# End-of-run rebalancing across queues and engines: the next-to-last pair's row stores, the last pair's second-half ReLU, and an earlier prefetch of the final weights

A Trainium2 kernel in raw Bass, reviewed for correctness before it was run.

## The reference

~~~python
import numpy as np
import jax
import jax.numpy as jnp
def _softmax(x, axis=-1):
    return jax.nn.softmax(x, axis=axis)
def _gelu(x):
    return jax.nn.gelu(x, approximate=True)
def _silu(x):
    return jax.nn.silu(x)
def _sigmoid(x):
    return jax.nn.sigmoid(x)
def _layernorm(x, axis=-1, eps=1e-05):
    m = jnp.mean(x, axis=axis, keepdims=True)
    v = jnp.var(x, axis=axis, keepdims=True)
    return (x - m) / jnp.sqrt(v + eps)
def _scatter_add(tgt, idx, src, axis=0):
    return tgt.at[idx].add(src)
def _segment_sum(src, seg, n):
    return jax.ops.segment_sum(src, seg, n)
kernel_name = 'mk_vit_tower_cls_d1_tok_img1024_r4_43019d'
def setup_inputs(seed: int=0):
    np.random.seed(seed)
    _w = jnp.asarray
    def _rec_inputs():
        import jax
        import jax.numpy as jnp
        _rk = jax.random.key(seed)
        x = -0.00016672 + 0.999947 * jax.random.normal(jax.random.fold_in(_rk, 1), (64, 3, 224, 224), jnp.float32)
        cls_tok = 0.02 * jax.random.normal(jax.random.fold_in(_rk, 5), (1, 1, 256), jnp.float32)
        return (x, cls_tok)
    x, cls_tok = _rec_inputs()
    def _L0_tok_setup():
        import jax, jax.numpy as jnp
        import numpy as np
        P = 16
        DIM = 256
        CH = 3
        H = W_IMG = 96
        BATCH = 64
        PATCH_DIM = CH * P * P
        def positional_embedding(dim):
            d = dim // 2
            w = jnp.power(10000.0 * jnp.ones(d, dtype=jnp.float32), 2.0 * jnp.arange(d, dtype=jnp.float32) / d)
            sin = jnp.sin(w)
            cos = jnp.cos(w)
            return jnp.stack([sin, cos], axis=1).reshape(-1)
        key = jax.random.key(seed)
        k1, k2, k3 = jax.random.split(key, 3)
        x = jax.random.normal(k1, (BATCH, CH, H, W_IMG), dtype=jnp.float32)
        W = jax.random.normal(k2, (DIM, PATCH_DIM), dtype=jnp.float32) * (1.0 / np.sqrt(PATCH_DIM))
        b = jax.random.normal(k3, (DIM,), dtype=jnp.float32) * 0.02
        return {'x': x, 'W': W, 'b': b}
    _L0_tok_all = _L0_tok_setup()
    _L0_tok_in = {k: v for k, v in _L0_tok_all.items() if k in ('W', 'b')}
    del _L0_tok_all
    def _L0_attn_setup():
        import jax, jax.numpy as jnp
        import numpy as np
        NUM_HEADS = 16
        def _stablemax3_s(x):
            pos = 1.0 + x * (1.0 + 0.5 * x * (1.0 + x / 3.0))
            neg = 1.0 / (1.0 - x * (1.0 - 0.5 * x * (1.0 - x / 3.0)))
            return jnp.where(x >= 0, pos, neg)
        def stablemax3(logits, axis=-1):
            logits = logits - jnp.max(logits, axis=axis, keepdims=True)
            s = _stablemax3_s(logits)
            return s / jnp.sum(s, axis=axis, keepdims=True)
        key = jax.random.key(seed)
        k1, k2, k3 = jax.random.split(key, 3)
        B, S, D = (2, 512, 256)
        x = jax.random.normal(k1, (B, S, D), dtype=jnp.float32)
        w_qkv = jax.random.normal(k2, (3 * D, D), dtype=jnp.float32) * 0.02
        w_out = jax.random.normal(k3, (D, D), dtype=jnp.float32) * 0.02
        b_out = jnp.zeros((D,), dtype=jnp.float32)
        return {'x': x, 'w_qkv': w_qkv, 'w_out': w_out, 'b_out': b_out}
    _L0_attn_all = _L0_attn_setup()
    _L0_attn_in = {k: v for k, v in _L0_attn_all.items() if k in ('w_qkv', 'w_out', 'b_out')}
    del _L0_attn_all
    def _L0_ffn_setup():
        import jax, jax.numpy as jnp
        import numpy as np
        B, S, D, F, E = (4, 512, 256, 1024, 4)
        key = jax.random.key(seed)
        ks = jax.random.split(key, 8)
        sd = 1.0 / np.sqrt(D)
        sf = 1.0 / np.sqrt(F)
        return {'x': jax.random.normal(ks[0], (B, S, D), dtype=jnp.float32), 'W1': jax.random.uniform(ks[1], (E, D, F), jnp.float32, -sd, sd), 'b1': jax.random.uniform(ks[2], (E, F), jnp.float32, -sd, sd), 'W2': jax.random.uniform(ks[3], (E, F, D), jnp.float32, -sf, sf), 'b2': jax.random.uniform(ks[4], (E, D), jnp.float32, -sf, sf), 'Wu': jax.random.uniform(ks[5], (D, 1), jnp.float32, -sd, sd), 'bu': jax.random.uniform(ks[6], (1,), jnp.float32, -sd, sd)}
    _L0_ffn_all = _L0_ffn_setup()
    _L0_ffn_in = {k: v for k, v in _L0_ffn_all.items() if k in ('W1', 'b1', 'W2', 'b2', 'Wu', 'bu')}
    del _L0_ffn_all
    return {'x': x, 'cls_tok': cls_tok, 'L0_tok_W': _L0_tok_in['W'], 'L0_tok_b': _L0_tok_in['b'], 'L0_attn_w_qkv': _L0_attn_in['w_qkv'], 'L0_attn_w_out': _L0_attn_in['w_out'], 'L0_attn_b_out': _L0_attn_in['b_out'], 'L0_ffn_W1': _L0_ffn_in['W1'], 'L0_ffn_b1': _L0_ffn_in['b1'], 'L0_ffn_W2': _L0_ffn_in['W2'], 'L0_ffn_b2': _L0_ffn_in['b2'], 'L0_ffn_Wu': _L0_ffn_in['Wu'], 'L0_ffn_bu': _L0_ffn_in['bu']}
def reference(x, cls_tok, L0_tok_W, L0_tok_b, L0_attn_w_qkv, L0_attn_w_out, L0_attn_b_out, L0_ffn_W1, L0_ffn_b1, L0_ffn_W2, L0_ffn_b2, L0_ffn_Wu, L0_ffn_bu):
    import jax
    import jax.numpy as jnp
    def _L0_tok_ref(x, W, b):
        import jax, jax.numpy as jnp
        import numpy as np
        P = 16
        DIM = 256
        CH = 3
        H = W_IMG = 96
        BATCH = 64
        PATCH_DIM = CH * P * P
        def positional_embedding(dim):
            d = dim // 2
            w = jnp.power(10000.0 * jnp.ones(d, dtype=jnp.float32), 2.0 * jnp.arange(d, dtype=jnp.float32) / d)
            sin = jnp.sin(w)
            cos = jnp.cos(w)
            return jnp.stack([sin, cos], axis=1).reshape(-1)
        n, c, h_full, w_full = x.shape
        h, w = (h_full // P, w_full // P)
        patches = x.reshape(n, c, h, P, w, P)
        patches = patches.transpose(0, 2, 4, 3, 5, 1)
        patches = patches.reshape(n, h * w, P * P * c)
        y = jnp.einsum('npd,ed->npe', patches, W) + b
        pos = positional_embedding(DIM)
        return y + pos
    def _L0_attn_ref(x, w_qkv, w_out, b_out):
        import jax, jax.numpy as jnp
        import numpy as np
        NUM_HEADS = 16
        def _stablemax3_s(x):
            pos = 1.0 + x * (1.0 + 0.5 * x * (1.0 + x / 3.0))
            neg = 1.0 / (1.0 - x * (1.0 - 0.5 * x * (1.0 - x / 3.0)))
            return jnp.where(x >= 0, pos, neg)
        def stablemax3(logits, axis=-1):
            logits = logits - jnp.max(logits, axis=axis, keepdims=True)
            s = _stablemax3_s(logits)
            return s / jnp.sum(s, axis=axis, keepdims=True)
        B, S, D = x.shape
        H = NUM_HEADS
        hd = D // H
        scale = hd ** (-0.5)
        qkv = x @ w_qkv.T
        qkv = qkv.reshape(B, S, 3, H, hd)
        qkv = jnp.transpose(qkv, (2, 0, 3, 1, 4))
        q, k, v = (qkv[0], qkv[1], qkv[2])
        attn = jnp.einsum('bhsd,bhtd->bhst', q, k) * scale
        attn = stablemax3(attn, axis=-1)
        out = jnp.einsum('bhst,bhtd->bhsd', attn, v)
        out = jnp.transpose(out, (0, 2, 1, 3)).reshape(B, S, D)
        return out @ w_out.T + b_out
    def _L0_ffn_ref(x, W1, b1, W2, b2, Wu, bu):
        import jax, jax.numpy as jnp
        import numpy as np
        B, S, D, F, E = (4, 512, 256, 1024, 4)
        n_exp = W1.shape[0]
        seq = x.shape[1]
        u = jax.nn.sigmoid(jnp.einsum('bsd,do->bso', x, Wu) + bu)[..., 0]
        k = jnp.clip(jnp.ceil(u * n_exp), 1, n_exp).astype(jnp.int32)
        h = jax.nn.relu(jnp.einsum('bsd,edf->bsef', x, W1) + b1)
        y = jnp.einsum('bsef,efd->bsed', h, W2) + b2
        s_idx = jnp.arange(seq)
        out = jnp.zeros_like(x)
        for i in range(1, n_exp + 1):
            e_idx = (s_idx + i - 1) % n_exp
            y_i = jnp.take_along_axis(y, e_idx[None, :, None, None], axis=2)[:, :, 0, :]
            w = jnp.where(k >= i, u / i, 0.0)
            out = out + w[..., None] * y_i
        return out
    h = _L0_tok_ref(x, L0_tok_W, L0_tok_b)
    h = jnp.concatenate([jnp.broadcast_to(cls_tok, (h.shape[0], 1, h.shape[2])), h], axis=1)
    h = h + _L0_attn_ref(_layernorm(h, axis=-1), L0_attn_w_qkv, L0_attn_w_out, L0_attn_b_out)
    h = h + _L0_ffn_ref(_layernorm(h, axis=-1), L0_ffn_W1, L0_ffn_b1, L0_ffn_W2, L0_ffn_b2, L0_ffn_Wu, L0_ffn_bu)
    return h
_drawn_inputs = setup_inputs
def setup_inputs(seed=0):
    import zlib
    import numpy as np
    out = dict(_drawn_inputs(seed))
    spreads = {'L0_attn_b_out': (0.0, 0.1)}
    factors = {'cls_tok': 30.098, 'L0_tok_b': 3.385, 'L0_ffn_b1': 8.0, 'L0_ffn_b2': 6.837}
    for name, (base, spread) in spreads.items():
        noise = np.random.default_rng([zlib.crc32(name.encode()), seed]).standard_normal(out[name].shape)
        drawn = base * np.exp(spread * noise) if base else spread * noise
        out[name] = jnp.asarray(drawn.astype(out[name].dtype))
    for name, factor in factors.items():
        out[name] = (out[name] * factor).astype(out[name].dtype)
    return out
~~~

## The kernel before

This version passed the check below.

Parts that the change does not touch are left out, as marked.

~~~python
from contextlib import ExitStack
import concourse.bass as bass
from concourse import mybir
F32 = mybir.dt.float32
ACT = mybir.ActivationFunctionType
ALU = mybir.AluOpType
AX = mybir.AxisListType
P = 128
EPS = 1e-5
LN3 = 1.0986122886681098
def vit_block(nc, xT, cls_tok, w_tok, b_tok, pos, w_qk, w_v, w_o, b_o, w1, b1, w2, b2, wu, bu,
              ident_in, head_mask_in, class_mask_in, out):
    B, _, KT, SP_ = xT.shape
    D = w_tok.shape[2]
    DK = D // P
    H, HD = 16, D // 16
    S = SP_ - 1
    HB = SP_ // 2
    E, _, _, F = w1.shape
    FB = F // P
    PAIRS = B // 2
    N = 2 * S
    NPAD = N + 2
    NB = -(-N // 32)
    NROW = NB * 32
    GP = 200
    UNITS = E * FB
    rows_of = (HB, S - HB)
    LAST = PAIRS - 1
    RING, RING2, RINGT = 6, 8, 5
    with ExitStack() as ctx:
        def sb(name, shape):
            return ctx.enter_context(nc.sbuf_tensor(name, shape, F32))
        def sem(name):
            return ctx.enter_context(nc.semaphore(name))
# ... lines 36 to 68 left out
        rden = sb("rden", [P, S])
        h2 = sb("h2", [P, 2, DK, NROW])
        xn2 = sb("xn2", [P, 2, DK, N])
        carrier = sb("carrier", [P, 1])
# ... lines 73 to 81 left out
        yw = sb("yw", [P, DK, N])
        rows = sb("rows", [P, DK, NROW])
        w1_sums = nc.dram_tensor("w1_sums", (E, FB // 2, P, 4, P), F32, kind="Internal").ap()
        w2_sums = nc.dram_tensor("w2_sums", (E, 4, P, FB // 2 * P), F32, kind="Internal").ap()
        ps = ctx.enter_context(nc.psum_tensor("ps", [P, 8, 512], F32))
        U0, U1, Y0, Y1 = 4, 5, 6, 7
        HOMES = (dict(embed0=U0, embed1=U1, mean=Y0, var=Y1, q00=U0, k00=Y0, q10=U1, k10=Y1, q01=U0, k01=Y0, q11=U1, k11=Y1, v0=U0, v1=U1,
# ... lines 89 to 93 left out
        LOW_HOMES = ((U0, 0, U0, 0, U0, U0, U0, U0), (0,) * 8, (0,) * 8)
        HK = KT // 2
# ... lines 96 to 116 left out
        x_in = sem("x_in")
        rows_out = sem("rows_out")
        pool_const = sem("pool_const")
        prep = sem("prep")
# ... lines 121 to 189 left out
        u1_ready = sem("u1_ready")
        u2_ready = sem("u2_ready")
        r1_ready = sem("r1_ready")
        r2_ready = sem("r2_ready")
        t_ready = sem("t_ready")
        prod_done = sem("prod_done")
# ... lines 196 to 201 left out
        y_ready = sem("y_ready")
        rows_ready = sem("rows_ready")
        final_in = sem("final_in")
        final_done = sem("final_done")
# ... lines 206 to 210 left out
        def bank(piece, pair):
            return ps[:, home(piece, pair), :]
        def wait(eng, s, value):
            if value > 0:
                eng.wait_ge(s, value)
        def run_steps(step):
            for pair in range(-1, PAIRS + 2):
# ... lines 218 to 233 left out
        def hidden(c):
            first = c % RING * N
            return hT[:, first:first + N]
        def hidden2(c):
            first = RING * N + c % RING2 * N
            return hT[:, first:first + N]
# ... lines 240 to 242 left out
        COUPLES = FB // 2
        STEP = E * COUPLES
        PRODUCTS = 7
        def up_first(c):
            return ps[:, U0, c % 2 * S:(c % 2 + 1) * S]
        up_second = ps[:, U1, 0:N]
        down_both = ps[:, Y0, 0:N]
        emb_both = ps[:, HOMES[2]["embed"], 0:2 * (S - 1)]
        PLACES = {2: ((0, 0, 4),), 3: ((1, 0, 4),), 4: ((2, 0, 4),), 5: ((3, 0, 4),), 6: ((4, 0, 4),), 7: ((5, 0, 3),),
                  8: ((5, 3, 4), (6, 0, 1)), 9: ((6, 1, 4),)}
        def products_of(c, k):
            return at(c // COUPLES, PRODUCTS, k)
        def raw(e):
            return hT[:, e * FB * D:(e + 1) * FB * D].rearrange("p (h g m c) -> p h g m c", h=2, g=COUPLES, m=2)
        def raw1(e):
            return hT[:, e * FB * D:(e + 1) * FB * D].rearrange("p (k h g c) -> p k h g c", k=DK, h=2, g=COUPLES)
        CONSTS = 5
        LATE = 4 + E
        POOL_CONSTS = 9
        PREP = 4
        STORES = 4 * (DK + 1)
        LAST_STORES = 4 * DK * 2
        FINAL = PAIRS * E - 1
        final_a = x[:].rearrange("p a k s -> p (a k s)")[:, 0:2 * COUPLES * P].rearrange("p (i g c) -> p i g c", i=2, g=COUPLES)
        def final_y(m):
            return ps[:, m, 0:N]
        def store_last(eng, a, m):
            eng.wait_ge(rows_ready, LAST + 1 + m)
            to = out[LAST * N:(LAST + 1) * N, m * P + 32 * a:m * P + 32 * a + 32]
            full = (NB - 1) * 32
            eng.dma_start(to[0:full].rearrange("(j n) c -> n j c", n=32),
                          rows[32 * a:32 * a + 32, m, 0:full].rearrange("p (j c) -> p j c", c=32)).then_inc(rows_out, 16)
            eng.dma_start(to[full:N], rows[32 * a:32 * a + N - full, m, full:NROW]).then_inc(rows_out, 16)
        block = ctx.enter_context(nc.Block())
        @block.sync
        def _(sp):
            def load_x(f):
                if f == 2:
                    sp.wait_ge(emb_done, 2)
                if f > 2:
                    sp.wait_ge(emb7_done, at(f - 3, 5, 5))
                sp.dma_start(pixels(f)[:], xT[2 * f:2 * f + 2].rearrange("a p k s -> p a k s")).then_inc(x_in, 16)
            def store(t, a):
                sp.wait_ge(rows_ready, at(t, 1, 1))
                to = out[t * N:(t + 1) * N, :].rearrange("n (m a c) -> n a m c", m=DK, a=4)
                full = (NB - 1) * 32
                for m in range(DK):
                    sp.dma_start(to[0:full, a, m, :].rearrange("(j n) c -> n j c", n=32),
                                 rows[32 * a:32 * a + 32, m, 0:full].rearrange("p (j c) -> p j c", c=32)).then_inc(rows_out, 16)
                sp.dma_start(to[full:N, a], rows[32 * a:32 * a + N - full, :, full:NROW]).then_inc(rows_out, 16)
            def load_x_part(c):
                e, g = c // COUPLES % E, c % COUPLES
                wait(sp, up_first_done, 2 * c - 2)
                sp.dma_start(w1s[:, c % 2, 0], w1[e][:, 0, g * P:(g + 1) * P]).then_inc(wx_in[c % 2], 16)
                sp.dma_start(w1s[:, c % 2, 1], w1_sums[e, g, :, 0]).then_inc(wx_in[c % 2], 16)
            def load_z_part(c):
                e, g = c // COUPLES % E, c % COUPLES
                wait(sp, up_second_done, 2 * c - 2)
                sp.dma_start(w1s[:, c % 2, 2:4], w1[e][:, 1, :].rearrange("p (h g x) -> p h g x", h=2, g=COUPLES)[:, :, g]).then_inc(wz_in[c % 2], 16)
                sp.dma_start(w1s[:, c % 2, 4:7], w1_sums[e, g, :, 1:4]).then_inc(wz_in[c % 2], 16)
            def load_a(x, i):
                wait(sp, prod_done, at(x - 1, PRODUCTS, (1, 7, 5)[i]))
                f, m = ((0, 0), (1, 0), (1, 1))[i]
# ... lines 306 to 325 left out
                for i, half, m in ((0, 1, 1), (1, 0, 0), (2, 0, 1), (3, 1, 0)):
                    sp.dma_start(w2_sums[e, i].rearrange("p (g c) -> p g c", g=COUPLES), raw(e)[:, half, :, m, :]).then_inc(ws_out, 16)
            load_x_part(0)
            for i in range(3):
                load_a(0, i)
            sp.wait_ge(ws_out, 64 * E)
            for i in range(4):
                load_s(0, i)
            def step(pair, has_b, has_f, has_n, has_t):
                n, t = pair - 1, pair - 2
                for s in range(16):
                    if s == 2 and pair >= 0 and pair + 2 < PAIRS:
                        load_x(pair + 2)
                    c, x = n * STEP + s, n * E + s // 4
                    if has_n and c + 1 < PAIRS * STEP:
                        load_x_part(c + 1)
                    if has_n:
                        load_z_part(c)
                    if has_n and s % 4 == 2 and x > 0:
                        load_a(x, 0)
                    if s % 4 in (0, 1) and x > 1 and (has_n or has_t and s < 2):
                        load_a(x - 1, (2, 1)[s % 4])
                    if has_n and s % 4 == 2 and 0 < x < FINAL:
                        load_s(x, 1)
                    if has_n and s % 4 == 3 and 0 < x < FINAL:
                        load_s(x, 2)
                        load_s(x, 0)
                    if has_n and s % 4 == 1 and x > 1:
                        load_s(x - 1, 3)
                    if n == LAST and s == 8:
                        sp.wait_ge(emb7_done, at(LAST - 2, 5, 5))
                        sp.dma_start(final_a[:, 0], w2[E - 1][:, COUPLES:2 * COUPLES, 0:P]).then_inc(final_in, 16)
                        sp.dma_start(final_a[:, 1], w2[E - 1][:, 0:COUPLES, P:2 * P]).then_inc(final_in, 16)
                    if 8 <= s < 12 and has_t and t < LAST:
                        store(t, s - 8)
            run_steps(step)
            for m in range(DK):
                for a in range(2):
                    store_last(sp, a, m)
            sp.wait_ge(rows_out, STORES * 16 * LAST + LAST_STORES * 16)
        @block.gpsimd
        def _(pool):
            nc.gpsimd.memset(mean_w[:], 1.0 / D).then_inc(pool_const, 1)
            for tile in (ones, v):
                nc.gpsimd.memset(tile[:], 1.0).then_inc(pool_const, 1)
            for tile in (xn, q_max, k_one, lows, h2, zb):
                nc.gpsimd.memset(tile[:], 0.0).then_inc(pool_const, 1)
            pool.wait_ge(pool_const, POOL_CONSTS)
            def sum_h(f):
                pool.wait_ge(h_ready, at(f, 2, 2))
                if f > 1:
                    pool.wait_ge(v_done, at(f - 1, 2, 2))
                nc.gpsimd.tensor_tensor(sums_of(f)[:, 0], h[:, f % 2, 0, :], h[:, f % 2, 1, :], ALU.add).then_inc(hs_ready, 1)
            def sum_squares(f):
                pool.wait_ge(sq_ready, at(f, 1, 1))
                part = sums_of(f)
                nc.gpsimd.tensor_tensor(part[:, 0], part[:, 0], part[:, 1], ALU.add).then_inc(sqs_ready, 1)
            def sum_h2(b):
                pool.wait_ge(h2_ready, at(b, 2, 2))
                wait(pool, up_second_done, at(b - 1, 2 * STEP, 0))
                nc.gpsimd.tensor_tensor(xn2[:, b % 2, 0, :], h2[:, b % 2, 0, 0:N], h2[:, b % 2, 1, 0:N], ALU.add).then_inc(hs2_ready, 1)
            def sum_squares2(b):
                pool.wait_ge(sq2_ready, at(b, 1, 1))
# ... lines 389 to 420 left out
            def pixel_sums(f, i):
# ... lines 422 to 427 left out
                else:
                    pool.wait_ge(pt_ready, at(f - 2, 4, i))
                to, first, second = ((t1, b12, b11), (t3, b12, b22), (b12, b22, t1), (t4, b21, b12))[i]
                nc.gpsimd.tensor_tensor(to, first, second, ALU.subtract).then_inc(pt_ready, 1)
            def token_sums(b):
                n2 = xn2[:, b % 2]
                b12 = n2[:, 0, S:N]
                pool.wait_ge(xn2_ready, at(b, 1, 1))
                wait(pool, up_second_done, at(b - 1, 2 * STEP, 0))
                nc.gpsimd.tensor_tensor(xt13[:, b % 2, 0], b12, n2[:, 0, 0:S], ALU.subtract).then_inc(xt_ready, 1)
                nc.gpsimd.tensor_tensor(xt13[:, b % 2, 1], b12, n2[:, 1, S:N], ALU.subtract).then_inc(xt_ready, 1)
# ... lines 439 to 441 left out
            def token_sums_4(b):
                wait(pool, up_second_done, at(b, 2 * STEP, -1))
                pool.wait_ge(xt_ready, at(b, 4, 3))
                nc.gpsimd.tensor_tensor(xt4[:], xn2[:, b % 2, 1, 0:S], xn2[:, b % 2, 0, S:N], ALU.subtract).then_inc(xt_ready, 1)
            def relu_2(c):
                pool.wait_ge(u2_ready, c + 1)
                nc.gpsimd.tensor_scalar(hidden2(c), hidden2(c), 0.0, None, ALU.max).then_inc(r2_ready, 1)
            def hidden_sums(c):
                b11, b12, b21, b22 = hidden(c)[:, 0:S], hidden(c)[:, S:N], hidden2(c)[:, 0:S], hidden2(c)[:, S:N]
                pool.wait_ge(r1_ready, c + 1)
                if c >= RINGT:
                    pool.wait_ge(prod_done, products_of(c - RINGT, 4))
                nc.gpsimd.tensor_tensor(hidden_t(c, 0), b12, b11, ALU.subtract).then_inc(t_ready, 1)
                pool.wait_ge(r2_ready, c + 1)
                nc.gpsimd.tensor_tensor(hidden_t(c, 1), b12, b22, ALU.subtract).then_inc(t_ready, 1)
                pool.wait_ge(t_ready, 4 * c + 2)
# ... lines 458 to 462 left out
            def gates(n):
                pool.wait_ge(gate, at(n, 9, 3))
                wait(pool, yw_ready, 2 * n * E)
                def places(flat, first, count):
                    return flat.rearrange("p (q r) -> p r q", r=E)[:, first:first + count, :]
                def weights(first, count):
                    return w_e[:, first:first + count * (2 * GP + 1)].rearrange("p (r x) -> p r x", x=2 * GP + 1)[:, :, 0:2 * GP:E]
                nc.gpsimd.tensor_copy(weights(0, E), places(ez[:], 0, E))
                for i, above in ((1, -LN3), (2, 0.0), (3, LN3)):
                    pool.wait_ge(gate, at(n, 9, 2 * i + 1))
                    nc.gpsimd.tensor_scalar(u[:], zb[:], above, 1.0 / (i + 1), ALU.is_gt, ALU.mult).then_inc(gate, 1)
                    pool.wait_ge(gate, at(n, 9, 2 * i + 2))
                    for first, place, count in ((i * 2 * GP, 0, E - i), (E - i, E - i, i)):
                        ins = nc.gpsimd.tensor_tensor(weights(first, count), places(ez[:], place, count), places(u[:], place, count), ALU.mult)
                    ins.then_inc(gate, 1)
            def y_added(x, m):
                pool.wait_ge(yw_ready, at(x, 2, 2 - m))
                part = h2[:, x // E % 2, m, 0:N]
                nc.gpsimd.tensor_tensor(part, part, yw[:, m, :], ALU.add).then_inc(y_ready, 1)
            def step(pair, has_b, has_f, has_n, has_t):
                b, f, n, t = pair, pair + 1, pair - 1, pair - 2
                for s in range(16):
                    c = n * STEP + s
                    if s == 0 and has_n:
                        token_sums_4(n)
                    if c >= 2 and (has_n or has_t and s < 2) and (c - 2) // COUPLES < FINAL:
                        hidden_sums(c - 2)
                    if s == 2 and has_f and f != 1:
                        sum_squares(f)
                    if c >= 1 and (has_n or has_t and s < 1):
                        relu_2(c - 1)
                    if s == (1 if f == 1 else 0) and has_f:
                        sum_h(f)
                    if s == 3 and f == 1:
                        sum_squares(f)
                    if s == 3 and f == 1:
                        for e in range(E):
                            up_weight_sums(e)
                        for e in range(E):
                            weight_sums(e)
                        embed_weight_sums()
                    if s in (6, 7, 9, 10) and pair > 0 and pair + 2 < PAIRS:
                        pixel_sums(pair + 2, (6, 7, 9, 10).index(s))
                    if s == 11 and has_b:
                        sum_h2(b)
                    if s == 13 and has_b:
                        sum_squares2(b)
                    if s in (11, 13) and pair == 0:
                        for i in (s - 11, s - 10):
                            pixel_sums(2, i)
                    if s == 15 and has_b:
                        token_sums(b)
                    x = n * E + s // 4 - 1
                    if s % 4 == 3 and has_n and x >= 0:
                        y_added(x, 1)
                    if s % 4 == 0 and (has_n and x >= 1 or s == 0 and has_t):
                        y_added(x - 1, 0)
                    if s == 5 and has_n:
                        gates(n)
            run_steps(step)
        @block.scalar
        def _(act):
# ... lines 525 to 532 left out
                act.dma_start(dst[:], src.rearrange("(k p) -> p k", p=P), allow_slow_non_contiguous=True).then_inc(late_in, 16)
            for e in range(E):
                act.dma_start(b2s[:, e, :], b2[e].rearrange("(k p) -> p k", p=P), allow_slow_non_contiguous=True).then_inc(late_in, 16)
            act.wait_ge(const_in, 16 * CONSTS)
            act.wait_ge(pool_const, POOL_CONSTS)
            act.wait_ge(prep, PREP)
            def bias1(c, half):
                column = c % COUPLES + half * COUPLES
                return b1s[:, c // COUPLES % E, column:column + 1]
            def up_p1(c):
                act.wait_ge(up_first_done, 2 * c + 1)
                if c < RING:
                    act.wait_ge(ws_out, 64 * E)
                else:
                    act.wait_ge(prod_done, products_of(c - RING, 1))
                    act.wait_ge(t_ready, 4 * (c - RING) + 4)
                nc.scalar.activation(hidden(c)[:, 0:S], up_first(c), ACT.Identity, bias=bias1(c, 0)).then_inc(up1_kept, 1)
            def up_v(c):
                act.wait_ge(up_first_done, 2 * c + 2)
                if c >= RING:
                    act.wait_ge(prod_done, products_of(c - RING, 2))
                nc.scalar.activation(hidden(c)[:, S:N], up_first(c), ACT.Identity, bias=bias1(c, 0)).then_inc(upv_kept, 1)
            def up_x(c):
                act.wait_ge(up_first_done, 2 * c + 3)
                wait(act, u2_ready, c)
                nc.scalar.activation(up_xs[:], up_first(c), ACT.Identity, bias=bias1(c, 1)).then_inc(upx_kept, 1)
            def relu_1(c):
                act.wait_ge(u1_ready, c + 1)
                nc.scalar.activation(hidden(c), hidden(c), ACT.Relu).then_inc(r1_ready, 1)
            def down_p1(x):
                act.wait_ge(prod_done, at(x, PRODUCTS, 1))
                wait(act, y_ready, at(x, 2, 0))
                nc.scalar.activation(yw[:, 0, 0:S], down_both[:, 0:S], ACT.Copy).then_inc(down1_kept, 1)
            def down_v(x):
                act.wait_ge(prod_done, at(x, PRODUCTS, 2))
                nc.scalar.activation(yw[:, 0, S:N], down_both[:, 0:S], ACT.Copy).then_inc(downv_kept, 1)
            def down_x(x):
                act.wait_ge(prod_done, at(x, PRODUCTS, 3))
                wait(act, d2_ready, x)
                nc.scalar.activation(down_xs[:], down_both[:, 0:S], ACT.Copy).then_inc(downx_kept, 1)
            def square(b, k, half):
                act.wait_ge(gap_done, at(b, 8, k + 1))
                wait(act, av_done, at(b, 4, (k - 4) // 2 + 1))
                nc.scalar.activation(probs[:, k % 4, 4 * half:4 * half + 4, :].rearrange("p (r j) s -> p r (j s)", j=2),
                                     ps[0:HB, 2 * half:2 * half + 2, 0:N], ACT.Square, bias=1.5).then_inc(square_ready, 1)
            def log_of(b, k):
                act.wait_ge(poly_ready, at(b, 16, 2 * k + 2))
                nc.scalar.activation(probs[:, k % 4], probs[:, k % 4], ACT.Ln, bias=6.0).then_inc(ln_ready, 1)
            def invert(b, k):
                act.wait_ge(ln_ready, at(b, 8, k + 1))
                nc.scalar.activation(probs[:, k % 4], probs[:, k % 4], ACT.Exp, scale=-1.0).then_inc(probs_ready, 1)
            def halves(b, a):
                img, o = a // 2, a % 2
                act.wait_ge(av_done, at(b, 4, a + 1))
                wait(act, out_done, at(b - 1, 2, 2))
                nc.scalar.activation(att[:, o, img * S:(img + 1) * S], weighed(b, a)[:, 0:S], ACT.Copy, scale=head_mask[:, 0:1]).then_inc(half_ready, 1)
                wait(act, att_ready, at(b, 4, a))
                nc.scalar.activation(den[:], weighed(b, a)[:, 0:S], ACT.Copy, scale=head_mask[:, 1:2]).then_inc(half_ready, 1)
            def h_of(f, m):
# ... lines 592 to 679 left out
                q_of(1, 0, 1)
                q_of(1, 1, 1)
                halves(0, 3)
                v_of(1, 0)
                squares2(0)
                v_of(1, 1)
                rs2_of(0, True)
                emb_p1(2)
                emb_v(2)
                gate_product(0)
                emb_x(2)
            def step(pair, has_b, has_f, has_n, has_t):
                if pair == -1:
                    return first_step()
                if pair == 0:
                    return second_step()
                b, f, n, t = pair, pair + 1, pair - 1, pair - 2
                unit = [0]
                def evens(s):
                    c = n * STEP + s
                    if c >= 2 and (has_n or has_t and s < 2):
                        relu_1(c - 2)
                    if c >= 1 and (has_n or has_t and s == 0):
                        up_x(c - 1)
                    if has_n:
                        up_p1(c)
                def odds(s):
                    if has_n:
                        up_v(n * STEP + s)
                def downs(s, keep):
                    x = n * E + s // 4 - 1
                    if has_n and x >= 0:
                        keep(x)
                def relus(count):
                    for j in range(unit[0], unit[0] + count):
                        if j % FB == 4 and j > 16:
                            downs(j // 2, down_v)
                        (evens, odds)[j % 2](j // 2)
                    unit[0] += count
                relus(1)
                for k in range(8):
                    if k % 4 == 1:
                        downs(k, down_p1)
                    if k % 4 == 2:
                        downs(k, down_x)
                    if has_b:
                        square(b, k, 0)
                    if k in (3,):
                        relus(1)
                    if has_b:
                        square(b, k, 1)
                    if k in (6, 7) and has_b:
                        halves(b, k - 5)
                    if k == 0 and has_n:
                        ez_of(n)
                    if k not in (3,):
                        relus(1)
                    if has_b and k > 0:
                        invert(b, k - 1)
# ... lines 739 to 742 left out
                    if k == 4 and has_b:
                        halves(b, 0)
                    if has_b and k not in (3, 4, 7):
                        log_of(b, k)
                    if k in (4, 5) and has_f:
                        q_of(f, k - 4, 0)
                    relus(1)
                    if has_b and k in (3, 4, 7):
                        log_of(b, k)
                    if k == 1 and has_f:
                        squares(f)
                    if k == 2 and has_f:
                        rs_of(f)
                if has_b:
                    invert(b, 7)
                for k in range(8):
                    if k % 4 == 1:
                        downs(8 + k, down_p1)
                    if k % 4 == 2:
                        downs(8 + k, down_x)
                    if k == 1 and has_b:
                        halves(b, 3)
                    relus(1)
                    if k in (0, 1) and has_f:
                        q_of(f, k, 1)
                    if k == 6 and has_f:
                        v_of(f, 1)
                    if k != 6:
                        relus(1)
                    if k == 4 and has_b:
                        squares2(b)
                    if k in (4, 5, 6) and pair + 2 < PAIRS:
                        (emb_p1, emb_v, emb_x)[k - 4](pair + 2)
                    if k == 5 and has_b:
                        rs2_of(b, has_f)
                    if k == 6 and has_b:
                        gate_product(b)
            run_steps(step)
            for m in range(DK):
                for a in range(2, 4):
                    store_last(act, a, m)
        @block.vector
        def _(dve):
            dve.wait_ge(const_in, 16 * CONSTS)
            dve.wait_ge(pool_const, POOL_CONSTS)
            nc.vector.tensor_tensor(bias_e[:], bias_e[:], pos_c[:], ALU.add).then_inc(prep, 1)
            for p in range(2):
                for m in range(DK):
                    ins = nc.vector.tensor_copy(two(h[:, p, m, :])[:, :, 0], cls_c[:, m:m + 1].broadcast_to((P, 2)))
            ins.then_inc(prep, 1)
            for o in range(DK):
                ins = nc.vector.tensor_reduce(out=spare[:, o, :], in_=ident[:].rearrange("p (r j x) -> p j r x", j=2, x=HD)[:, :, :, carrier_row(o)], op=ALU.add,
                                              axis=AX.X, negate=True)
            ins.then_inc(prep, 1)
            nc.vector.tensor_scalar(q_scale[:], head_mask[:], -float(HD) ** -0.5, None, ALU.mult).then_inc(prep, 1)
            dve.wait_ge(prep, PREP)
            def poly(b, k, half):
                dve.wait_ge(square_ready, at(b, 16, 2 * k + half + 1))
                part = probs[:, k % 4, 4 * half:4 * half + 4, :].rearrange("p (r j) s -> p r (j s)", j=2)
# ... lines 802 to 857 left out
            def low(f, k):
                img, o, half = block_of(f, k)
                rows = rows_of[half]
                dve.wait_ge(low_done, at(f, 8, k + 1))
                wait(dve, lowT_done, at(f - 1, 2, img + 1))
                nc.vector.tensor_reduce(out=lows[0:rows, img, half, :].rearrange("p (h x) -> p h x", x=HD)[:, :, carrier_row(o)].rearrange("p (r j) -> p r j", j=2),
                                        in_=low_block(f, k)[0:rows, :, 0:N].rearrange("p r (j s) -> p r j s", j=2), op=ALU.min, axis=AX.X).then_inc(low_ready, 1)
            def q_max_of(f, img):
                dve.wait_ge(lowT_done, at(f, 2, img + 1))
# ... lines 867 to 872 left out
            def h2_of(b, m):
                dve.wait_ge(late_in, 16 * LATE)
                dve.wait_ge(out_done, at(b, 2, m + 1))
                wait(dve, rows_ready, at(b - 2, 1, 1))
                nc.vector.scalar_tensor_tensor(out=h2[:, b % 2, m, 0:N], in0=bank(f"out{m}", b)[:, 0:N], scalar=bo_c[:, m:m + 1], in1=h[:, b % 2, m, :],
                                               op0=ALU.add, op1=ALU.add).then_inc(h2_ready, 1)
# ... lines 879 to 892 left out
            def up_sums_2(c):
# ... lines 894 to 897 left out
                else:
                    dve.wait_ge(prod_done, products_of(c - RING2, 7))
                    dve.wait_ge(t_ready, 4 * (c - RING2) + 4)
                nc.vector.tensor_tensor(two(hidden2(c)), two(up_second), up_xs[:].unsqueeze(1).broadcast_to((P, 2, S)), ALU.add).then_inc(u2_ready, 1)
            def up_sums_1(c):
                dve.wait_ge(up_second_done, 2 * c + 2)
# ... lines 904 to 922 left out
            def final_rows():
                dve.wait_ge(gate, at(LAST, 9, 9))
                dve.wait_ge(rows_out, STORES * 16 * LAST)
                for m in range(DK):
                    part = h2[:, LAST % 2, m, 0:N]
                    dve.wait_ge(final_done, m + 1)
                    dve.wait_ge(y_ready, at(FINAL, 2, 0))
# ... lines 930 to 933 left out
                    dve.wait_ge(final_ready, 2 * m + 2)
                    nc.vector.transpose(rows[:, m, :], h2[:, LAST % 2, m, :]).then_inc(rows_ready, 1)
            def emb_sums_2(f):
                dve.wait_ge(emb7_done, at(f - 2, 5, 4))
# ... lines 938 to 946 left out
            def rows_of_pair(t):
                dve.wait_ge(y_ready, at(t, 2 * E, 2 * E))
                wait(dve, rows_out, at(t, STORES * 16, 0))
                for m in range(DK):
                    ins = nc.vector.transpose(rows[:, m, :], h2[:, t % 2, m, :])
                ins.then_inc(rows_ready, 1)
            def first_step():
                centre(0)
# ... lines 955 to 963 left out
            def second_step():
# ... lines 965 to 1004 left out
                emb_sums_2(2)
            def step(pair, has_b, has_f, has_n, has_t):
                if pair == -1:
                    return first_step()
# ... lines 1009 to 1011 left out
                def even(s):
                    c, x = n * STEP + s, n * E + s // 4 - 1
                    if c >= 1 and (has_n or has_t and s == 0):
                        up_sums_2(c - 1)
                    if s % 4 == 3 and has_n and x >= 0:
                        down_sums_2(x)
                def odd_up(s):
                    c = n * STEP + s
                    if c >= 1 and (has_n or has_t and s == 0):
                        up_sums_1(c - 1)
                def odd_down(s):
                    x = n * E + s // 4 - 1
                    if s % 4 == 0 and (has_n and x >= 1 or has_t and s == 0):
                        down_sums_1(x - 1)
                def late(s):
                    x = n * E + s // 4 - 1
                    if s % 4 == 3 and has_n and x >= 0:
                        y_weighted(x, 1)
                    if s % 4 == 0 and (has_n and x >= 1 or has_t and s == 0):
                        y_weighted(x - 1, 0)
                for k in range(8):
# ... lines 1033 to 1058 left out
                    if k == 2 and has_n:
                        sigmoid_2(n)
                    if k == 6 and has_t and t < LAST:
                        rows_of_pair(t)
                    if k == 3 and has_f:
# ... lines 1064 to 1111 left out
        def _(pe):
            mm = nc.tensor.matmul
            def transpose(dst, src, rows):
                return mm(dst, src, ident[0:rows, 0:rows], is_transpose=True, start=True, stop=True)
            def add_product(place, weights, rows, start=False):
                return mm(place, weights, rows, start=start, stop=True, skip_group_check=True)
            def tokens(c, i, img):
                return xn2[:, c // STEP % 2, i, img * S:(img + 1) * S]
            def up_half_1(c, ends, begins):
                old, w = c - 1, w1s[:, (c - 1) % 2]
                wait(pe, upv_kept, c)
                if ends:
                    pe.wait_ge(wz_in[old % 2], 32 * (old // 2 + 1))
                    ins = add_product(up_first(old), w[:, 5], xt13[:, old // STEP % 2, 1])
                if begins:
                    pe.wait_ge(xn2_ready, c // STEP + 1)
                    pe.wait_ge(zb_ready, 1)
                    pe.wait_ge(wx_in[c % 2], 32 * (c // 2 + 1))
                    ins = add_product(up_first(c), w1s[:, c % 2, 0], tokens(c, 0, 0), start=True)
                ins.then_inc(up_first_done, 1)
                if ends:
                    wait(pe, u1_ready, old)
                    pe.wait_ge(xt_ready, at(old // STEP, 4, 4))
                    add_product(up_second[:, S:N], w[:, 4], xt13[:, old // STEP % 2, 0], start=True)
                    add_product(up_second[:, 0:S], w[:, 3], xt4[:]).then_inc(up_second_done, 1)
            def up_half_2(c, ends, begins):
                old, w = c - 1, w1s[:, (c - 1) % 2]
                if begins:
                    pe.wait_ge(xt_ready, at(c // STEP, 4, 3))
                    wait(pe, upx_kept, c)
                    pe.wait_ge(up1_kept, c + 1)
                    add_product(up_first(c), w1s[:, c % 2, 1], tokens(c, 0, 1)).then_inc(up_first_done, 1)
                if ends:
                    pe.wait_ge(u2_ready, c)
                    add_product(up_second[:, S:N], w[:, 6], tokens(old, 1, 1))
                    add_product(up_second[:, 0:S], w[:, 2], tokens(old, 1, 0), start=True).then_inc(up_second_done, 1)
            def product(x, k, g_from, g_to):
# ... lines 1149 to 1170 left out
                for g in range(g_from, g_to):
# ... lines 1172 to 1177 left out
                    lhs = (w_a[:, 0, g], s[:, 1], s[:, 2], s[:, 0], w_a[:, 2, g], s[:, 3], w_a[:, 1, g])[k]
                    rhs = (hidden(c)[:, 0:S], hidden(c)[:, S:N], hidden_t(c, 1), hidden_t(c, 0), hidden_t(c, 2), hidden2(c)[:, S:N], hidden2(c)[:, 0:S])[k]
                    ins = add_product(place, lhs, rhs, start=g == 0 and k in (0, 3, 6))
                if g_to == COUPLES:
# ... lines 1182 to 1193 left out
            def lowest(f, k, *free):
                img, o, half = block_of(f, k)
                rows = rows_of[half]
                pe.wait_ge(q_ready, at(f, 4, 2 * img + o + 1))
                pe.wait_ge(k_ready, at(f, 4, 2 * img + o + 1))
# ... lines 1199 to 1201 left out
                for j in range(2):
                    for r in range(4):
                        ins = mm(low_block(f, k)[0:rows, r, j * S:(j + 1) * S], q_max[32 * r:32 * r + 32, o, j, first:first + rows],
                                 k_one[32 * r:32 * r + 32, o, j, img * S:(img + 1) * S], start=True, stop=True)
                ins.then_inc(low_done, 1)
# ... lines 1207 to 1333 left out
            def second_step():
# ... lines 1335 to 1384 left out
                lows_to_columns(1, 1, (low_ready, at(1, 8, 8)), (q_max_ready, at(1, 4, 2)))
            def step(pair, has_b, has_f, has_n, has_t):
                if pair == -1:
                    return first_step()
# ... lines 1389 to 1392 left out
                def experts(count):
                    for j in range(place[0], place[0] + count):
                        c = n * STEP + j // 2
                        ending = c >= 1 and (has_n or has_t and j < 2)
                        if ending or has_n:
                            (up_half_1, up_half_2)[j % 2](c, ending, has_n)
                        for i in (0, 1):
# ... lines 1400 to 1521 left out
            def final_products():
                pe.wait_ge(final_in, 32)
                pe.wait_ge(poly_ready, at(PAIRS, 16, 0))
                for m in range(DK):
                    for g in range(COUPLES):
                        c = FINAL * COUPLES + g
                        pe.wait_ge(r1_ready, c + 1)
                        mm(final_y(m), (w_a[:, 0, g], final_a[:, 1, g])[m], hidden(c), start=g == 0, stop=False)
                        pe.wait_ge(r2_ready, c + 1)
                        if (m, g) == (1, 0):
                            pe.wait_ge(wa_in[2], 16 * PAIRS * E)
                        ins = mm(final_y(m), (final_a[:, 0, g], w_a[:, 2, g])[m], hidden2(c), start=False, stop=g == COUPLES - 1)
                    ins.then_inc(final_done, 1)
            run_steps(step)
            final_products()
def kernel(x, cls_tok, L0_tok_W, L0_tok_b, L0_attn_w_qkv, L0_attn_w_out, L0_attn_b_out, L0_ffn_W1, L0_ffn_b1,
# ... lines 1538 to 1557 left out
    pos = np.stack([np.sin(freq), np.cos(freq)], axis=1).reshape(-1).astype(np.float32)
    rows = np.arange(128)
    head_mask = np.stack([(rows // 16) % 2 == 0, (rows // 16) % 2 == 1], axis=1).astype(np.float32)
    token = np.arange(2)[:, None] * hb + np.arange(hb)[None, :]
    class_mask = (token[..., None] % e == np.arange(e)) & (token[..., None] < s)
# ... lines 1563 to 1585 left out
    args = [nc.dram_tensor("in_" + name, a.shape, mybir.dt.from_np(a.dtype), kind="ExternalInput").ap() for name, a in arrays.items()]
    rows_padded = -(-n * s // 512) * 512
    out = nc.dram_tensor("out_rows", (rows_padded, d), F32, kind="ExternalOutput").ap()
# ... lines 1589 to 1592 left out
~~~

## The change

The change shortens the tail of the pipeline, where the ScalarE has little left to do. The row stores of the next-to-last pair move from the sync queue to the ScalarE queue, spread over eight points of the step. The ReLU of `hidden2` for the last pair's sixteen couples moves from GpSimd to ScalarE. The two `w2` blocks for `final_products` are fetched one step earlier into the free pixel buffer.

~~~diff
--- before.py
+++ after.py
@@ -272,8 +272,17 @@
             full = (NB - 1) * 32
             eng.dma_start(to[0:full].rearrange("(j n) c -> n j c", n=32),
                           rows[32 * a:32 * a + 32, m, 0:full].rearrange("p (j c) -> p j c", c=32)).then_inc(rows_out, 16)
             eng.dma_start(to[full:N], rows[32 * a:32 * a + N - full, m, full:NROW]).then_inc(rows_out, 16)
+        def store_last_but_one(eng, k):
+            a, m = k // 2, k % 2
+            eng.wait_ge(rows_ready, LAST)
+            to = out[(LAST - 1) * N:LAST * N, :].rearrange("n (m a c) -> n a m c", m=DK, a=4)
+            full = (NB - 1) * 32
+            eng.dma_start(to[0:full, a, m, :].rearrange("(j n) c -> n j c", n=32),
+                          rows[32 * a:32 * a + 32, m, 0:full].rearrange("p (j c) -> p j c", c=32)).then_inc(rows_out, 16)
+            if m == DK - 1:
+                eng.dma_start(to[full:N, a], rows[32 * a:32 * a + N - full, :, full:NROW]).then_inc(rows_out, 16)
         block = ctx.enter_context(nc.Block())
         @block.sync
         def _(sp):
             def load_x(f):
@@ -351,13 +360,13 @@
                         load_s(x, 2)
                         load_s(x, 0)
                     if has_n and s % 4 == 1 and x > 1:
                         load_s(x - 1, 3)
-                    if n == LAST and s == 8:
+                    if n == LAST - 1 and s == 8:
                         sp.wait_ge(emb7_done, at(LAST - 2, 5, 5))
                         sp.dma_start(final_a[:, 0], w2[E - 1][:, COUPLES:2 * COUPLES, 0:P]).then_inc(final_in, 16)
                         sp.dma_start(final_a[:, 1], w2[E - 1][:, 0:COUPLES, P:2 * P]).then_inc(final_in, 16)
-                    if 8 <= s < 12 and has_t and t < LAST:
+                    if 8 <= s < 12 and has_t and t < LAST - 1:
                         store(t, s - 8)
             run_steps(step)
             for m in range(DK):
                 for a in range(2):
@@ -488,9 +497,9 @@
                     if c >= 2 and (has_n or has_t and s < 2) and (c - 2) // COUPLES < FINAL:
                         hidden_sums(c - 2)
                     if s == 2 and has_f and f != 1:
                         sum_squares(f)
-                    if c >= 1 and (has_n or has_t and s < 1):
+                    if c >= 1 and (has_n or has_t and s < 1) and c - 1 < LAST * STEP:
                         relu_2(c - 1)
                     if s == (1 if f == 1 else 0) and has_f:
                         sum_h(f)
                     if s == 3 and f == 1:
@@ -558,8 +567,11 @@
                 nc.scalar.activation(up_xs[:], up_first(c), ACT.Identity, bias=bias1(c, 1)).then_inc(upx_kept, 1)
             def relu_1(c):
                 act.wait_ge(u1_ready, c + 1)
                 nc.scalar.activation(hidden(c), hidden(c), ACT.Relu).then_inc(r1_ready, 1)
+            def relu_2_of_last(c):
+                act.wait_ge(u2_ready, c + 1)
+                nc.scalar.activation(hidden2(c), hidden2(c), ACT.Relu).then_inc(r2_ready, 1)
             def down_p1(x):
                 act.wait_ge(prod_done, at(x, PRODUCTS, 1))
                 wait(act, y_ready, at(x, 2, 0))
                 nc.scalar.activation(yw[:, 0, 0:S], down_both[:, 0:S], ACT.Copy).then_inc(down1_kept, 1)
@@ -705,8 +717,10 @@
                         up_p1(c)
                 def odds(s):
                     if has_n:
                         up_v(n * STEP + s)
+                    if n * STEP + s > LAST * STEP and (has_n or has_t and s == 0):
+                        relu_2_of_last(n * STEP + s - 1)
                 def downs(s, keep):
                     x = n * E + s // 4 - 1
                     if has_n and x >= 0:
                         keep(x)
@@ -768,8 +782,10 @@
                     if k == 6 and has_f:
                         v_of(f, 1)
                     if k != 6:
                         relus(1)
+                    if has_t and t == LAST - 1:
+                        store_last_but_one(act, k)
                     if k == 4 and has_b:
                         squares2(b)
                     if k in (4, 5, 6) and pair + 2 < PAIRS:
                         (emb_p1, emb_v, emb_x)[k - 4](pair + 2)
~~~

## The check

The check is the build for the chip, then a run in the instruction-level simulator with its race detector on. The run must end, and the outputs must be finite and agree with the reference within bounds. The ways it can end:

A. it passes
B. a data race: two accesses to the same memory (SBUF, PSUM or DRAM) that nothing orders, a PSUM bank conflict among them
C. a semaphore race: a wait that different increments can meet, or an increment or clear that is not ordered with a wait and can change what the wait sees
D. deadlock or hang: instructions wait on each other for ever, whether the build finds the cycle, the simulator stops, or the run times out
E. NaN or inf turns up in an output or on the way
F. wrong values: finite, but they differ from the reference by more than the check allows
G. a read of memory that was never written or still holds another tile's data, or an access out of bounds
H. the build refuses the kernel: no space, an operand or instruction that the hardware rules do not allow, or a check of the builder such as low-precision accumulation
I. the chip stops the program with an error

## The review, before the run

Constants: S=197, N=394, PAIRS=32, LAST=31, STEP=16, FINAL=127. Step 32 has n=31, t=30 and no has_b or has_f. Step 33 is the drain.

**`r2_ready` (least trusted place).** This semaphore now has two incrementing engines.
- Counts: GpSimd stops at `c - 1 < LAST * STEP`, so it does c=0..495. ScalarE runs for `n * STEP + s > LAST * STEP`, which is 496..510 in step 32 plus 511 from `has_t and s == 0` in step 33. The total is 512, with no gap or repeat.
- Danger: a wait for 496 could be met by 495 GpSimd increments plus ScalarE's first, if `relu_2(495)` were still in flight. `u2_ready` alone does not exclude this.
- The order comes from elsewhere. In ScalarE's loop at k=1, `downs(k, down_p1)` precedes unit 3, which is `odds(1)`. `down_p1(123)` waits `y_ready` for 2·123=246.
- The 246th increment is `y_added(122, 0)`, issued by GpSimd at s=0 after `relu_2(495)`. Completion in program order on one engine is already relied on, as in `gates`, where only the last of two writes increments. The handover is therefore ordered.

**`hidden2` data.**
- `relu_2_of_last` waits `u2_ready` c+1, the same guard as before.
- `hidden_sums` for 496..507 waits `r2_ready` c+1 explicitly, and `final_products` waits it for 508..511.
- Slot reuse: `up_sums_2(c)` waits the seventh product and `t_ready` of c−8. Both follow the ScalarE write, through `hidden_sums` at least.
- Waiting on `r2_ready` no longer implies earlier GpSimd work is done. `final_products` touches nothing of GpSimd's, and `final_rows` waits `y_ready` itself.

**Deadlock through the ReLU.**
- `odds(s)` first issues `up_v`, freeing PE. It then waits for `up_sums_2` of the preceding couple, at VectorE's `even(s)`.
- Its inputs are `up_x`, issued in ScalarE's preceding `evens(s)`, and a product of `up_half_1`, which PE issues before the `up_half_2` that `up_v` already awaited.
- The old program already made `evens(s+1)` wait for VectorE's later `odd_up(s)`. Only ScalarE work between those units could newly close a cycle. At step 32 the visible candidates, `down_v` and the new stores apart, need has_b or has_f. A `down_v` there would feed VectorE only two couples later.
- In step 33, `up_x(511)` precedes `relu_2_of_last(511)`.

**Stores of pair 30.**
- Eight calls give a=k//2, m=k%2: eight main DMAs plus four tails, which equals STORES=12. Addresses match `store`.
- SP now stops at t<30, so nothing is stored twice or skipped.
- `rows_ready` ≥ 31 is what `at(30,1,1)` was.
- `final_rows` waits `rows_out` ≥ 12·16·31=5952, which covers all ScalarE stores before `rows` is overwritten.
- ScalarE increments cannot satisfy VectorE's earlier wait for 5760. They need `rows_of_pair(30)`, which follows that wait.
- SP's final total is unchanged, and every store DMA is in it.
- Blocking: ScalarE first waits after unit 18. The transpose needs `y_added(123, 0)` at GpSimd s=4. The old SP store blocked at s=8 without a hang, so the transpose cannot depend on later couples.

**`final_a`.**
- It lies in `x`.
- The wait for `emb7_done` 29·5+5=150 covers its last product and, through `pt_ready`, the pixel differences.
- No visible code touches `x` in steps 30 or 31, so fetching at step 31 is as safe as at step 32.
- `final_in` still totals 32.

**Numerics and legality.** Relu equals max with 0. The in-place fp32 SBUF activation matches `relu_1`. ScalarE already issues similar DMAs in `store_last`. No PSUM access is added.

The remaining risk is in elided lines: ScalarE work between units, and any hidden use of `x`.

A 87%, B 3%, C 4%, D 3%, E 0.5%, F 1%, G 0.5%, H 0.5%, I 0.5%.
Forecast: A.

## The result

The version passed the check. It also gave the right result on a Trainium2 chip.

## Which parts matter

Each of these was run through the same check:

- the change without its part at lines 355 to 355 (from `if n == LAST and s == 8:`) of the kernel before: passed the check

## Why

**The `r2_ready` handover.** This is the riskiest place, because two engines now increment one semaphore.
- GpSimd does couples 0..495 under `c - 1 < LAST * STEP`. ScalarE does 496..511 under `n * STEP + s > LAST * STEP`, the last one in the drain step. That makes 512 increments, none missing and none doubled.
- Counts alone do not exclude ScalarE's first increment overtaking `relu_2(495)`. `down_p1(123)` does. It precedes `odds(1)` on ScalarE and has `wait(act, y_ready, at(x, 2, 0))`, which is 246. The 246th increment is `y_added(122, 0)`, which GpSimd issues after `relu_2(495)`.
- With `>=` in the ScalarE guard, couple 495 would be done twice. The semaphore would then run one ahead, so a reader could start before its couple's ReLU. That slip was not run.

**The new ScalarE wait on `u2_ready`.** `relu_2_of_last(c)` waits for `u2_ready` c+1.
- The next even unit already runs `relu_1(c)`, which waits for `u1_ready` c+1. That needs `up_sums_1(c)`, which waits for `up_second_done` 2c+2. PE's `up_half_2(c + 1)` gives that count only after `pe.wait_ge(u2_ready, c)`, which for this call is c+1.
- So ScalarE had to wait for the same event before, one unit later. Only work between the two units could close a new cycle. In step 32 the visible work there is the `downs` and the new stores.

**ScalarE blocking on `rows_ready`.** The first `store_last_but_one` stands after `evens(9)`. The holder is VectorE's `rows_of_pair(30)`, which needs `y_added(123, 0)` from GpSimd at s=4.
- The earlier version passed with SP's wait for the transpose at s=8, before `load_z_part(505)`. `up_sums_2(505)` needs products of that load, so it cannot precede the transpose.
- In the printed lines, VectorE's sums for the couples up to 504 need ScalarE only as far as `evens(9)`, which stands before the new wait. The ReLUs of couple 504 come later, in `odds(9)` and `evens(10)`.
- The exact place of VectorE's k == 6 among the couples is in left-out lines. The pass settles that there is no hang.

**The `rows` buffer.**
- Eight calls issue eight main DMAs and, under `if m == DK - 1`, four tails. This equals `STORES` = 12.
- SP stops at `t < LAST - 1`, so pair 30 is stored once. `final_rows` waits for `STORES * 16 * LAST` = 5952, the full total issued so far, before it overwrites `rows`.
- Had SP kept `t < LAST`, pair 30 would have counted twice. VectorE could then have overwritten `rows` under a store in flight. That was not run.

**The `final_a` prefetch.**
- It overlays `x`. The last `load_x` is f=31, in step 29. The wait for `emb7_done` 150 covers the last embedding product, and `final_products` still waits for 32 on `final_in`.
- With this part left out, the change also passed. The earlier fetch is therefore neither needed for correctness nor harmful to it.

The evidence does not separate the other parts. Neither the store move nor the ReLU move was run alone.

## On a chip

This version did give the right result on a Trainium2 chip, so what the simulator left open here was answered for that run; other timings are not shown. The handover also rests on a later GpSimd instruction not completing before an earlier one. The Trainium skill's page "GPSIMD Engine Reference" supports this: each core starts the next instruction only after its share of the previous one, and an instruction completes only when all eight cores are done.

## The review in hindsight

The forecast was right. The deciding step was the one on `r2_ready`: the review saw that a wait for 496 "could be met by 495 GpSimd increments plus ScalarE's first". It then found the order in `down_p1(123)` and `y_added(122, 0)` instead of trusting the counts.

One step was thinner than its conclusion. "The old SP store blocked at s=8 without a hang, so the transpose cannot depend on later couples" carries a stall of SP over to a stall of ScalarE. The two engines stop at different points: ScalarE now waits before `odds(9)` and before `down_p1(125)`, neither of which SP's stall held up. The argument needs one more step. VectorE uses the results for expert unit 125 only from s=11 on, after `up_sums_2(505)`, which the old stall already ruled out.

The deadlock paragraph on the ReLU could also have been shorter and firmer. `relu_1(c)` already depends on the same `u2_ready` value through `up_half_2`.

## What to carry to other kernels

When work moves to another engine but keeps its semaphore, check the total and also the switch itself: find the wait that keeps the new engine's first increment behind the old engine's last. When a blocking store moves to another queue, list what that queue still had to issue for whoever produces the data. Where several DMAs can be in flight together on one semaphore, check that each wait equals everything issued on that semaphore so far, from every queue, since the Trainium skill's page "DMA: Bandwidth & Descriptors" says an intermediate value does not tell which bytes have landed.
